# A change to a kernel

A Trainium2 kernel in raw Bass. Each change is traced through the code before it is run; then its result is given, and at the end why.

## The inputs

From the reference program:

~~~python
kernel_name = 'mk_conv_preact_d4_conv_nchw32_r4_824ed0'
~~~

The reference program's inputs, by name, type and shape:

~~~text
x: float32 [16, 32, 64, 64]
L0_conv_weights_r: float32 [4, 32, 32, 8, 16]
L0_conv_weights_i: float32 [4, 32, 32, 8, 16]
L1_conv_gain: float32 [1, 6]
L2_conv_weight: float32 [32, 32, 5, 5]
L3_conv_weights: float32 [32, 32, 64, 64]
~~~

## The kernel

This version passes the check below. Parts that the changes do not touch are left out, as marked.

~~~python
from contextlib import ExitStack
import numpy as np
import concourse.bass as bass
from concourse import mybir
F32 = mybir.dt.float32
F16 = mybir.dt.float16
I32 = mybir.dt.int32
ALU = mybir.AluOpType
ACT = mybir.ActivationFunctionType
AX = mybir.AxisListType
B, C, N = 16, 32, 64
P = 128
Q = B * C // P
IB = P // C
PIX = N * N
CH = 512
NCH = PIX // CH
ROWS = CH // N
SLOT = N // 2
KT = 16
K2 = 8
BAND = 50
L0_BLOCKS = [list(range(0, N - BAND - K2)), list(range(BAND, N - K2)), list(range(N - K2, N)),
             list(range(N - BAND - K2, N - BAND))]
L0_OFF = [0, 6, 12, 20]
KX = sum(len(b) for b in L0_BLOCKS)
SLOT_AT = [[8 * (f // 2) + 2 * k + f % 2 for k in range(4)] for f in range(SLOT // 4)]
PS = 8
NB = 6
KS = 5
# ... lines 31 to 34 left out
START = 32
# ... lines 36 to 47 left out
    kx = np.array(sum(L0_BLOCKS, []))
# ... lines 49 to 67 left out
    for half in range(2):
# ... lines 69 to 85 left out
    ky = np.minimum(y, PS - y).astype(np.float32)
# ... lines 87 to 110 left out
        high = out[k].astype(np.float16)
# ... lines 112 to 123 left out
class Program:
    def __init__(self, nc, ctx, ins, out):
        self.nc, self.ins, self.out, self.names = nc, ins, out, set()
        self.ctx = ctx
        self.X = self.sb(ctx, "X", [P, Q, PIX])
        self.ident = self.sb(ctx, "ident", [P, P])
        self.pair = self.sb(ctx, "pair", [P, P])
# ... lines 131 to 139 left out
        self.banks = ctx.enter_context(nc.psum_tensor("bank", [P, 8, CH], F32))
        self.psum = [self.banks[:, i] for i in range(8)]
        self.zero = self.sb(ctx, "zero", [P, 1])
        self.pace = self.sem("pace")
        self.kf = nc.dram_tensor("kf", (SLOT // 4, 2, P, C // IB, IB * N), F32, kind="Internal").ap()
        self.kf_stored = [self.sem(f"kf_stored{p}") for p in range(2)]
        self.xf = nc.dram_tensor("xf", (Q, 2, C, KT, KX * 2 * IB), F32, kind="Internal").ap()
    def sb(self, ctx, name, shape, dt=F32):
        return ctx.enter_context(self.nc.sbuf_tensor(name, shape, dt))
    def sem(self, name):
        assert name not in self.names
        self.names.add(name)
        return self.ctx.enter_context(self.nc.semaphore(name))
    def keep_warm(self, pe, n):
        for _ in range(n):
# ... lines 155 to 159 left out
        at = (NCH + 2) * q
# ... lines 161 to 168 left out
    def stats_stage(self, name, loads=(), copies=()):
        summed, read, deviation, done = (self.sem(f"{name}_{x}") for x in ("sum", "var", "dev", "norm"))
        gm, sm = self.gm, self.psum[0]
        const = self.sem(f"{name}_const")
        with self.nc.Block() as block:
            @block.sync
            def _(sp):
                for t, n in loads:
                    sp.dma_start(t[:], self.ins[n]).then_inc(const, 16)
                for to, of in copies:
                    sp.dma_start(to, of).then_inc(const, 16)
                if loads or copies:
                    sp.wait_ge(const, 16 * (len(loads) + len(copies)))
            @block.tensor
            def _(pe):
                pe.matmul(sm[:, 0:2 * Q], self.pair[:], self.st[:].rearrange("p q t -> p (q t)"),
                          start=True, stop=True).then_inc(summed, 1)
            @block.scalar
            def _(act):
                act.wait_ge(read, 4)
                act.activation(self.sd[:], self.var[:], ACT.Sqrt, bias=self.eps[:, 0:1]).then_inc(deviation, 1)
            @block.vector
            def _(dve):
                dve.wait_ge(summed, 1)
                dve.tensor_copy(gm[:].rearrange("p q t -> p (q t)"), sm[:, 0:2 * Q]).then_inc(read, 1)
                dve.wait_ge(read, 1)
                dve.tensor_tensor(self.var[:], gm[:, :, 0], gm[:, :, 0], ALU.mult).then_inc(read, 1)
                dve.wait_ge(read, 2)
                dve.tensor_tensor(self.var[:], gm[:, :, 1], self.var[:], ALU.subtract).then_inc(read, 1)
                dve.wait_ge(read, 3)
                dve.tensor_scalar(self.var[:], self.var[:], 0.0, None, ALU.max).then_inc(read, 1)
                dve.wait_ge(deviation, 1)
                dve.reciprocal(self.rstd[:], self.sd[:]).then_inc(done, 1)
                dve.wait_ge(done, 1)
                dve.scalar_tensor_tensor(self.shift[:], gm[:, :, 0], -1.0, self.rstd[:], ALU.mult, ALU.mult)
    def normalise(self, act, dst, q, c, ready, patches=False):
        to, of = dst[:, c * CH:(c + 1) * CH], self.X[:, q, c * CH:(c + 1) * CH]
        if patches:
            to = to.rearrange("p (a y x) -> p a y x", a=PS, x=PS)
            of = of.rearrange("p (y a x) -> p a y x", y=PS, x=PS)
        act.activation(to, of, ACT.Identity,
                       scale=self.rstd[:, bass.ds(q, 1)], bias=self.shift[:, bass.ds(q, 1)]).then_inc(ready, 1)
def kernel_spectra_stage(pr, loads, filt):
    nc, ps = pr.nc, pr.psum
    tiles = C // IB
    QUADS = SLOT // 4
    const, first, loaded = pr.sem("ks_const"), pr.sem("ks_first"), [[pr.sem(f"ks_load{p}{g}") for g in range(2)] for p in range(2)]
    x_loaded, layer_const = pr.sem("ks_x"), pr.sem("ks_layer_const")
    turned, rows_read = pr.sem("ks_turned"), pr.sem("ks_rows_read")
    made, made_read = pr.sem("ks_made"), pr.sem("ks_made_read")
    stored, step, eps = pr.kf_stored, pr.sem("ks_step"), pr.sem("ks_eps")
    x_groups = pr.ins["x"].rearrange("(q b) c h w -> q (b c) (h w)", b=IB)
# ... lines 221 to 227 stand in the diff
            @block.sync
            def _(sp):
                sp.dma_start(fw[:], pr.ins["ks_fw"]).then_inc(first, 16)
                def load(n, p):
                    for g in range(2):
                        at = slice(g * PIX // 2, (g + 1) * PIX // 2)
                        sp.dma_start(src[p][:].rearrange("p c m x -> p (c m x)")[:, at],
                                     pr.ins["L3_conv_weights"][n][:, at]).then_inc(loaded[p][g], 16)
                load(0, 0)
                for t, n in ((fh, "ks_fh"), (fh0, "ks_fh0"), (pr.ident, "ident"), (pr.pair, "pair")):
                    sp.dma_start(t[:], pr.ins[n]).then_inc(const, 16)
                load(1, 1)
                with sp.Fori(0, Q - 1) as i:
                    sp.dma_start(pr.X[:, i, :], x_groups[i]).then_inc(x_loaded, 16)
                    for p in range(2):
                        sp.wait_ge(turned, START + 8 * i + 4 * p + 4)
# ... lines 244 to 250 left out
            def _(pe):
                def transform_rows(n, p, m, nth):
                    for g in range(2):
                        if m == 0:
                            pe.wait_ge(loaded[p][g], 16 * nth + 16)
                        pe.wait_ge(rows_read, START + 8 * n + 4 * m + 2 * g - 2)
                        for c in range(C // 4):
                            for r in range(2):
                                at = slice(r * N, (r + 1) * N)
                                last = pe.matmul(ps[2 * g + r][:, c * N:(c + 1) * N], src[p][at, C // 4 * g + c, m], fw[at],
                                                 start=True, stop=True)
                        last.then_inc(turned, 1)
                def transform_columns(n, p, u):
                    if u == 0:
# ... lines 265 to 282 stand in the diff
                    for u in (0, 1):
                        transform_columns(n - 1, 1 - p, u)
                    transform_rows(n, p, 1, nth)
                    for u in (2, 3):
                        transform_columns(n - 1, 1 - p, u)
                pe.sem_inc(turned, START)
                pe.sem_inc(made, START)
# ... lines 290 to 293 left out
                with pe.Fori(0, tiles // 2 - 1) as i:
# ... lines 295 to 298 left out
                    transform_columns(tiles - 1, 1, u)
            @block.vector
            def _(dve):
# ... lines 302 to 307 stand in the diff
                        n = 2 * i + p
                        for m in range(2):
                            if p == 1:
# ... lines 311 to 313 left out
                                    pr.chunk_stats(dve, i, c, step)
                            if m == 0:
                                dve.wait_ge(made, START + 4 * n - 4)
# ... lines 317 to 324 stand in the diff
            @block.scalar
            def _(act):
                act.sem_inc(made_read, START)
                for p in range(2):
                    act.sem_inc(stored[p], START)
                with act.Fori(0, tiles // 2) as i:
                    for p in range(2):
                        n = 2 * i + p
                        act.wait_ge(stored[p], START + 32 * i)
                        for u in range(4):
                            act.wait_ge(made, START + 4 * n + u + 1)
# ... lines 336 to 339 left out
                        act.wait_ge(made_read, START + 4 * n + 4)
                        for part in range(2):
                            act.dma_start(pr.kf[:, part, :, n, :].rearrange("s p n -> p s n"),
                                          spec[p][:, :, part].rearrange("p s o k -> p s (o k)")).then_inc(stored[p], 16)
class Forward:
    AHEAD = 3
    RING = 4
    def __init__(self, pr, ctx, name, mats, slot_at, rows_by_act, normal_by):
        self.pr, self.slot_at = pr, slot_at
        self.S = len(slot_at)
        self.RW = 2 * 2 * 4 * self.S
        self.fw, self.fh, self.fh0 = mats
# ... lines 352 to 355 left out
        self.at = {u: n for n, u in enumerate(self.units)}
        self.rows_by = ["act" if j in rows_by_act else "dve" for j in range(NCH)]
        self.normal_by = normal_by
        self.turned, self.turned_read, self.high, self.made, self.kept = (
            pr.sem(f"{name}_{n}") for n in ("turned", "turned_read", "high", "made", "kept"))
        self.ready = {e: pr.sem(f"{name}_ready_{e}") for e in ("act", "dve", "pool")}
        self.rows_read = {e: pr.sem(f"{name}_rows_read_{e}") for e in ("act", "dve")}
        self.src = pr.sb(ctx, f"{name}_src", [P, self.RING, CH])
        self.th, self.tl = (pr.sb(ctx, f"{name}_{n}", [P, self.RING, CH], F16) for n in ("th", "tl"))
        self.rows = [pr.sb(ctx, f"{name}_rows{p}", [P, N, 2, 4 * self.S]) for p in range(2)]
    def normal_count(self, e, q, j):
        return sum(self.normal_by(*divmod(m, NCH)) == e for m in range(NCH * q + j + 1))
# ... lines 368 to 384 left out
        ps, width = self.pr.psum, self.fh.shape[-1]
        def product(to, h, l, m):
            pe.matmul(to, h, m[:, 0], start=True, stop=False)
            pe.matmul(to, h, m[:, 1], start=False, stop=False)
            return pe.matmul(to, l, m[:, 0], start=False, stop=True)
# ... lines 390 to 425 left out
        turned = 0
# ... lines 427 to 441 left out
        pr = self.pr
# ... lines 443 to 445 left out
        to, of = self.src[:, (NCH * q + j) % self.RING], pr.X[:, q, j * CH:(j + 1) * CH]
        scale, shift = pr.rstd[:, q:q + 1], pr.shift[:, q:q + 1]
# ... lines 448 to 453 left out
        ps, units = self.pr.psum, self.units
# ... lines 455 to 480 left out
        ps, units = self.pr.psum, self.units
# ... lines 482 to 501 left out
def l0_forward_stage(pr, filt, mats, xb, wb, w_loaded, xb_loaded, y):
    nc, ps = pr.nc, pr.psum
    negated, moved = pr.sem("f0_negated"), [pr.sem(f"f0_moved{g}") for g in range(2)]
    S = KT // 4
    with ExitStack() as ctx:
        def normal_by(q, j):
            return "dve" if j in ((0, 1) if q == 0 else (2,)) else "act" if j in ((2,) if q == 0 else (6,)) else "pool"
        fwd = Forward(pr, ctx, "f0", mats, [[S * k + s for k in range(4)] for s in range(S)], (1, 5), normal_by)
        size = 2 * S * KX * 2 * IB
        xm = [y.rearrange("p t x r b -> p (t x r b)")[:, g * size:(g + 1) * size].rearrange(
            "p (t s x r b) -> p t s x r b", t=2, s=S, x=KX, r=2) for g in range(2)]
        with nc.Block() as block:
            @block.sync
            def _(sp):
                for p in range(2):
                    sp.wait_ge(pr.kf_stored[p], START + 16 * (C // IB))
                for w in range(4):
                    for part, n in enumerate(("L0_conv_weights_r", "L0_conv_weights_i")):
                        to = (w % 2 * 2 + part) * C
                        sp.dma_start(wb[to:to + C, w // 2].rearrange("p o x y -> p (o x y)"),
# ... lines 522 to 560 stand in the diff
                    made = bank[:, 0:IB * 2 * KX].rearrange("p (b k r) -> p k r b", b=IB, r=2)
# ... lines 562 to 573 stand in the diff
                    fwd.normalise(pool, "pool", 0, j)
                for kind, q, i in fwd.units:
                    if kind == 0:
                        fwd.normalise(pool, "pool", *divmod(NCH * q + i + fwd.RING, NCH))
                    else:
                        pool.wait_ge(fwd.kept, S * q + i + 1)
# ... lines 580 to 585 stand in the diff
    used = [len(b) for b in L0_BLOCKS]
    PAIR = 4 * K2
    seq = pr.sem("m0_seq")
    with ExitStack() as ctx:
        scaled = pr.sb(ctx, "c2_scaled", [P, C, KS * KS])
        parts = [pr.sb(ctx, f"c2_part{i}", [P, C, KS * KS], F16) for i in range(2)]
        with nc.Block() as block:
# ... lines 593 to 599 stand in the diff
                            m = PAIR * t + (n + PAIR // 2 * (w % 2)) % PAIR
                            kt, x = m // K2, m % K2
                            if x >= used[w]:
                                continue
                            at = slice(w % 2 * 2 * C, (w % 2 + 1) * 2 * C)
                            last = pe.matmul(ps[m // 16][w * C:(w + 1) * C, m % 16 * 2 * B:(m % 16 + 1) * 2 * B],
                                             wb[at, w // 2, :, x, kt],
                                             xb[at, w // 2, :, kt, x].rearrange("p q r b -> p r q b"),
                                             start=True, stop=True)
                    last.then_inc(mixed, 1)
            def copy_out(copy, t, bank):
                for kt in (2 * bank, 2 * bank + 1):
                    for w in range(4):
                        copy(y[kt % 4 * C:(kt % 4 + 1) * C, t, L0_OFF[w]:L0_OFF[w] + used[w]].rearrange(
                            "p x r b -> p (x r b)"),
# ... lines 615 to 621 stand in the diff
                    dve.wait_ge(mixed, t + 1)
# ... lines 623 to 628 stand in the diff
                    act.wait_ge(mixed, t + 1)
                    copy_out(act.copy, t, 2 * t + 1)
            @block.gpsimd
            def _(pool):
                for p in range(2):
                    pool.wait_ge(pr.kf_stored[p], START + 16 * (C // IB))
                pool.memset(y[:, :, KX:].rearrange("p s x r b -> p s (x r b)"), 0.0)
def l0_inverse_stage(pr, y, mats, loads, copies):
    nc, ps = pr.nc, pr.psum
    HALVES = KT // 8
    G = N // 16
    turned, turned_read, made, made_read = (pr.sem(f"i0_{n}") for n in (
        "turned", "turned_read", "made", "made_read"))
    turned2, turned2_read, pixels, added, step, next_const = (pr.sem(f"i0_{n}") for n in (
        "turned2", "turned2_read", "pixels", "added", "step", "next_const"))
    mh, mw = mats
    with ExitStack() as ctx:
        cols = pr.sb(ctx, "i0_cols", [P, HALVES, 4, IB, C])
        rows = pr.sb(ctx, "i0_rows", [P, N, KT, 2])
# ... lines 648 to 650 left out
            def _(sp):
                for t, n in loads:
                    sp.dma_start(t[:], pr.ins[n]).then_inc(next_const, 16)
                for to, of in copies:
                    sp.dma_start(to, of).then_inc(next_const, 16)
                sp.wait_ge(next_const, 16 * (len(loads) + len(copies)))
# ... lines 657 to 714 left out
            def _(dve):
                for q in range(Q):
                    for phase in range(2):
                        n = 2 * q + phase
                        dve.wait_ge(pixels, n + 1)
                        for h in range(4):
                            c = 2 * h + phase
                            x = pr.X[:, q, c * CH:(c + 1) * CH]
                            dve.tensor_tensor(x, x, ps[4 + h][:], ALU.add).then_inc(added, 1)
                        for h in range(4):
                            dve.wait_ge(added, 4 * n + h + 1)
                            pr.chunk_stats(dve, q, 2 * h + phase, step)
                    pr.group_stats(dve, q, step)
# ... lines 728 to 755 left out
def l3_inverse_stage(pr, xm, mats):
    nc, ps = pr.nc, pr.psum
    SG = SLOT // 4
    turned, first, first_read, made, pixels, added, stored = (pr.sem(f"i3_{n}") for n in (
        "turned", "first", "first_read", "made", "pixels", "added", "stored"))
# ... lines 761 to 774 left out
            def _(sp):
                for c in range(NCH):
                    for q in range(Q):
                        sp.wait_ge(added, Q * c + q + 1)
                        at = slice(c * CH, (c + 1) * CH)
                        sp.dma_start(out_groups[q][:, at], pr.X[:, q, at]).then_inc(stored, 16)
                sp.wait_ge(stored, 16 * NCH * Q)
# ... lines 782 to 860 left out
            def _(act):
                for a in range(SLOT):
                    copy_turned(act, act.copy, 1, a)
                for k in range(SLOT):
                    copy_made(act, act.copy, 1, k)
def l1_edge_stage(pr, means, tables, edge, mm):
    nc, ps = pr.nc, pr.psum
    window, meant = (pr.sem(f"e1_{n}") for n in ("window", "meant"))
    seq, root, picked, spread = (pr.sem(f"e1_{n}") for n in ("seq", "root", "picked", "spread"))
    zeroed = pr.sem("e1_zeroed")
    gained, mask, mats = (pr.sem(f"e1_{n}") for n in ("gained", "mask", "mats"))
# ... lines 872 to 892 left out
            def _(sp):
                sp.dma_start(gain[:], pr.ins["L1_conv_gain"].rearrange("a n -> n a")).then_inc(gained, 16)
            @block.scalar
            def _(act):
                act.wait_ge(seq, 10)
                act.activation(g1[:], g2[:], ACT.Sqrt, bias=sq_eps[:, 0:1]).then_inc(root, 1)
                act.wait_ge(spread, 1)
                for q in range(Q // 2):
                    widen(act.copy, q)
# ... lines 902 to 995 left out
def l1_filter_stage(pr, mm, edge):
    nc, ps = pr.nc, pr.psum
    UNITS, AHEAD, POOL_AHEAD, RING = NCH * Q, 3, 6, 3
    ready = {e: pr.sem(f"p1_ready_{e}") for e in ("act", "dve", "pool")}
    squared = {e: pr.sem(f"p1_squared_{e}") for e in ("act", "dve")}
    turned, turned_read, filtered = (pr.sem(f"p1_{n}") for n in ("turned", "turned_read", "filtered"))
    scaled, finished, added, summed = (pr.sem(f"p1_{n}") for n in ("scaled", "finished", "added", "summed"))
# ... lines 1003 to 1129 left out
            def _(pool):
                for n in range(AHEAD):
                    normalise(pool, "pool", n)
                for n in range(UNITS):
                    pool.wait_ge(scaled, n + 1)
                    x = block_of(n)
                    pool.tensor_tensor(x, x, tmp[n % RING][:], ALU.add).then_inc(finished, 1)
                    normalise(pool, "pool", n + POOL_AHEAD)
class Filter5:
    def __init__(self, pr, ctx):
        self.pr = pr
        self.raw = pr.sb(ctx, "c2_raw", [P, C, KS * KS])
        self.high, self.low = (pr.sb(ctx, f"c2_{n}", [P, 3, 3, 4, C], F16) for n in ("w_high", "w_low"))
# ... lines 1143 to 1147 left out
        self.loaded, self.found, self.spread = (pr.sem(f"c2_{n}") for n in (
            "w_loaded", "w_found", "w_spread"))
# ... lines 1150 to 1153 left out
    def clear(self, dve):
        dve.memset(self.ones[:], 1.0)
        dve.memset(self.high[:], 0.0)
        dve.memset(self.low[:], 0.0)
# ... lines 1158 to 1170 left out
    def find_power(self, dve):
# ... lines 1172 to 1177 left out
        dve.wait_ge(self.found, 2)
        dve.tensor_scalar(power[:, 1:2].bitcast(I32), power[:, 0:1].bitcast(I32), 0x7F800000, None,
                          ALU.bitwise_and).then_inc(self.found, 1)
# ... lines 1181 to 1187 stand in the diff
        dve.wait_ge(seq, 1)
        dve.tensor_copy(parts[0][:].rearrange(flat), scaled[:].rearrange(flat)).then_inc(seq, 1)
# ... lines 1190 to 1205 stand in the diff
    conv, added, step, scales = (pr.sem(f"c2_{n}") for n in ("conv", "added", "step", "scales"))
    HALF = CH // HN
    TILES = IB * HN // HALF
    PADS = 9
    with ExitStack() as ctx:
# ... lines 1211 to 1213 left out
        with nc.Block() as block:
            def row_parity(b, p):
                return p // 2 if b % 2 == 0 else 1 - p // 2
            def parity(q, b, p):
                ry, cx = row_parity(b, p), p % 2
# ... lines 1219 to 1221 left out
            def pad(eng, copy, q, b):
                eng.wait_ge(ready[b], 4 * q + 4)
                for p in range(4):
                    at, ry = slice(p * C, (p + 1) * C), row_parity(b, p)
# ... lines 1226 to 1267 left out
            def _(pool):
                for b in range(IB):
                    pool.sem_inc(low[b], START)
                with pool.Fori(1, Q) as q:
                    for b in range(IB):
                        low_part(pool, q, b)
# ... lines 1274 to 1281 left out
                        def product(odd, oy, ky, kx, t, rows, start, stop):
                            b = 2 * pair + odd
                            w = ((filt.high, filt.high, filt.low), (filt.high_odd, filt.high_odd, filt.low_odd))[odd][t]
                            d = (rh, rl, rh)[t]
                            y, x = HALF * half + 2 - ky, 2 - kx
                            return pe.matmul(ps[2 * n + (oy + odd) % 2][2 * oy * C:2 * (oy + 1) * C, :],
                                             w[rows, ky, kx, 2 * oy:2 * oy + 2].rearrange("p o c -> p (o c)"),
                                             d[rows, q, b, y:y + HALF, x:x + HN], start=start, stop=stop)
# ... lines 1290 to 1304 left out
            def _(dve):
# ... lines 1306 to 1317 left out
                with dve.Fori(0, Q) as q:
                    for n in range(TILES // 2):
                        half = n // 2
                        if n == 2:
                            dve.wait_ge(added, START + 32 * q + 16)
# ... lines 1323 to 1326 left out
                        for odd, oy, ox in np.ndindex(2, 2, 2):
                            b = 2 * (n % 2) + odd
                            at = slice(b * C, (b + 1) * C)
                            o = 2 * oy + ox
                            x = pr.X[at, q, :].rearrange("p (y r x s) -> p y r x s", r=2, x=HN, s=2)[
                                :, HALF * half:HALF * half + HALF, oy, :, ox]
                            of = ps[2 * n + (oy + odd) % 2][o * C:(o + 1) * C, :]
                            dve.scalar_tensor_tensor(x, of.rearrange("p (y x) -> p y x", x=HN),
                                                     filt.power[at, 2:3], x, ALU.mult, ALU.add).then_inc(added, 1)
                    dve.wait_ge(added, START + 32 * q + 32)
# ... lines 1337 to 1343 stand in the diff
        fwd = Forward(pr, ctx, "f3", mats, SLOT_AT, (3, 7), normal_by)
# ... lines 1345 to 1352 stand in the diff
            @block.vector
            def _(dve):
                fwd.low_parts(dve)
            @block.scalar
            def _(act):
                fwd.high_parts(act, lambda q, s, bank: act.copy(
                    xm[:, s, :, :, IB * q:IB * q + IB], bank[:].rearrange("p (b r k) -> p k r b", b=IB, r=2)))
            @block.gpsimd
# ... lines 1361 to 1465 stand in the diff
def four_layers(nc, ins, out, stop=None):
    with ExitStack() as ctx:
        pr = Program(nc, ctx, ins, out)
        last_fwd, fwd_loads = matrices(pr, ctx, [(n, [P, 2, P]) for n in ("l3_fw16", "l3_fh16", "l3_fh016")], F16)
        last_inv, inv_loads = matrices(pr, ctx, [("l3_ih", [P, P]), ("l3_first", [P, P]), ("l3_iw", [P, 2 * N])])
        last_loads = fwd_loads + inv_loads
        with ExitStack() as first:
            filt = Filter5(pr, first)
            with ExitStack() as layer:
                fwd, fwd_loads = matrices(pr, layer, [("l0_fw", [P, 2, 4 * KT]), ("l0_fh", [P, 2, 2 * KX])], F16)
                inv, inv_loads = matrices(pr, layer, [("l0_ih", [P, P]), ("l0_iw", [P, N])])
                kernel_spectra_stage(pr, fwd_loads + inv_loads + last_loads, filt)
                pr.stats_stage("n0")
                y = pr.sb(layer, "l0_y", [P, KT // 4, P // 4, 2, B])
                with ExitStack() as inner:
                    w_loaded, xb_loaded = pr.sem("l0_weights"), pr.sem("l0_xb_loaded")
                    xb = pr.sb(inner, "l0_xb", [P, 2, Q, KT, K2, 2, IB])
# ... lines 1483 to 1490 left out
                l0_inverse_stage(pr, y, inv, mean_loads + table_loads, filt.odd_copies())
# ... lines 1492 to 1499 left out
            l2_stage(pr, filt)
        if stop == 2: return dump(pr)
# ... lines 1502 to 1512 stand in the diff
    with pr.nc.Block() as block:
        @block.sync
        def _(sp):
            og = pr.out.rearrange("(q b) c h w -> q (b c) (h w)", b=IB)
            for q in range(Q):
                sp.dma_start(og[q], pr.X[:, q, :]).then_inc(s, 16)
            sp.wait_ge(s, 64)
# ... lines 1520 to 1532 left out
~~~

## The check

Each version is built for the chip and then run in the instruction-level simulator with its race detector on. The run must end, and the outputs must be finite and agree with the reference within bounds. A version can fail by a data race, a semaphore race, a deadlock, NaN or inf, wrong values, a read of memory that it has not written, or a refusal by the build. The simulator fills memory that was never written with NaN and refuses most reads of bytes that still belong to an earlier tile.

## Change 1, to the kernel above

~~~diff
--- before.py
+++ after.py
@@ -221,7 +221,7 @@
     with ExitStack() as ctx:
         spec = [pr.sb(ctx, f"ks_spec{p}", [P, QUADS, 2, IB, N]) for p in range(2)]
         src = [pr.sb(ctx, f"ks_src{p}", [P, C // 2, 2, P]) for p in range(2)]
-        rows = [pr.sb(ctx, f"ks_rows{p}", [P, 2, 2 * SLOT, C]) for p in range(2)]
+        rows = [pr.sb(ctx, f"ks_rows{p}", [P, 2, 2 * QUADS + 4, 4 * C]) for p in range(2)]
         fw = pr.sb(ctx, "ks_fw", [P, N])
         fh, fh0 = (pr.sb(ctx, f"ks_{n}", [P, 2, P]) for n in ("fh", "fh0"))
         with nc.Block() as block:
@@ -265,18 +265,17 @@
                         pe.wait_ge(rows_read, START + 8 * n + 8)
                     pe.wait_ge(made_read, START + 4 * n + u - 1)
                     banks = [ps[4 + 2 * (u % 2) + j] for j in range(2)]
-                    def product(f, m, j, part, slots, mats):
-                        half, at = slice(j * N, (j + 1) * N), SLOT * part + 4 * f
-                        to = (f % 2 * 2 + m) * P
-                        return pe.matmul(banks[j][0:slots * C, to:to + P],
-                                         rows[p][half, m, at:at + slots].rearrange("p s c -> p (s c)"), mats[half, part],
-                                         start=part == 0, stop=part == 1)
+                    def product(f, m, j, part, at, mats, start, stop):
+                        half, to = slice(j * N, (j + 1) * N), (f % 2 * 2 + m) * P
+                        return pe.matmul(banks[j][:, to:to + P], rows[p][half, m, at], mats[half, part],
+                                         start=start, stop=stop)
                     for f in (2 * u, 2 * u + 1):
                         for m, part, j in np.ndindex(2, 2, 2):
-                            last = product(f, m, j, part, 4, fh)
-                    if u == 0:
-                        for m, part, j in np.ndindex(2, 2, 2):
-                            last = product(0, m, j, part, 1, fh0)
+                            at = QUADS * part + f if f else 2 * QUADS + 2 * part
+                            last = product(f, m, j, part, at, fh, part == 0, part == 1 and f > 0)
+                        if f == 0:
+                            for m, part, j in np.ndindex(2, 2, 2):
+                                last = product(0, m, j, part, 2 * QUADS + 2 * part + 1, fh0, False, part == 1)
                     last.then_inc(made, 1)
                 def tile(n, p, nth):
                     transform_rows(n, p, 0, nth)
@@ -302,6 +301,8 @@
                 dve.memset(pr.eps[:], GN_EPS).then_inc(eps, 1)
                 dve.memset(pr.zero[:], 0.0).then_inc(eps, 1)
                 filt.clear(dve)
+                for p in range(2):
+                    dve.memset(rows[p][:, :, 2 * QUADS:2 * QUADS + 4], 0.0)
                 dve.sem_inc(rows_read, START)
                 with dve.Fori(0, tiles // 2) as i:
                     for p in range(2):
@@ -317,8 +318,13 @@
                             for g in range(2):
                                 dve.wait_ge(turned, START + 4 * n + 2 * m + g + 1)
                                 for r in range(2):
-                                    dve.tensor_copy(rows[p][:, m, :, C // 2 * g + r:C // 2 * (g + 1):2],
-                                                    ps[2 * g + r][:].rearrange("p (c n) -> p n c", n=N)
+                                    of = ps[2 * g + r][:].rearrange("p (c t n) -> p t c n", t=2, n=SLOT)
+                                    to = rows[p][:, m].rearrange("p f (c s) -> p f c s", s=4)[
+                                        :, :, C // 2 * g + r:C // 2 * (g + 1):2]
+                                    dve.tensor_copy(to[:, 0:2 * QUADS],
+                                                    ps[2 * g + r][:].rearrange("p (c f s) -> p f c s", c=C // 4, s=4))
+                                    dve.tensor_copy(to[:, 2 * QUADS:2 * QUADS + 3:2, :, 1:4], of[:, :, :, 1:4])
+                                    dve.tensor_copy(to[:, 2 * QUADS + 1:2 * QUADS + 4:2, :, 0], of[:, :, :, 0]
                                                     ).then_inc(rows_read, 1)
                     pr.group_stats(dve, i, step)
                 filt.find_largest(dve)
@@ -522,39 +528,35 @@
                                      pr.ins[n][w].rearrange("i o x y -> i (o x y)")).then_inc(w_loaded, 16)
                 for q in range(Q - 1):
                     sp.wait_ge(negated, S * q + S)
-                    for part in range(2):
-                        for k in range(4):
-                            sp.dma_start(pr.xf[q, part, :, S * k:S * k + S].rearrange("c k n -> c (k n)"),
-                                         xm[q % 2][k * C:(k + 1) * C, part].rearrange("p s k r b -> p (s k r b)")
-                                         ).then_inc(moved[q % 2], 16)
-                    sp.wait_ge(moved[q % 2], 128 * (q // 2) + 128)
+                    for k in range(4):
+                        sp.dma_start(pr.xf[q, :, :, S * k:S * k + S].rearrange("t c k n -> c t (k n)"),
+                                     xm[q % 2][k * C:(k + 1) * C].rearrange("p t s k r b -> p t (s k r b)")
+                                     ).then_inc(moved[q % 2], 16)
+                    sp.wait_ge(moved[q % 2], 64 * (q // 2) + 64)
                     for w in range(4):
-                        for part in range(2):
-                            to = (w % 2 * 2 + part) * C
-                            n = len(L0_BLOCKS[w])
-                            sp.dma_start(xb[to:to + C, w // 2, q, :, 0:n].rearrange("c k x r b -> c k (x r b)"),
-                                         pr.xf[q, part, :, :, L0_OFF[w] * 2 * IB:(L0_OFF[w] + n) * 2 * IB]
-                                         ).then_inc(xb_loaded, 16)
+                        to = w % 2 * 2 * C
+                        n = len(L0_BLOCKS[w])
+                        sp.dma_start(xb[to:to + 2 * C, w // 2, q, :, 0:n].rearrange("c k x r b -> c k (x r b)"),
+                                     pr.xf[q].rearrange("t c k n -> (t c) k n")[
+                                         :, :, L0_OFF[w] * 2 * IB:(L0_OFF[w] + n) * 2 * IB]).then_inc(xb_loaded, 16)
             @block.tensor
             def _(pe):
                 filt.spread_largest(pe)
                 fwd.products(pe)
-            def last_group(eng, copy, blocks):
+            def last_group(eng, copy, pieces):
                 eng.wait_ge(negated, S * Q)
-                for w in blocks:
+                for piece in pieces:
+                    w, part, k = piece // 8, piece // 4 % 2, piece % 4
                     n = len(L0_BLOCKS[w])
-                    for part in range(2):
-                        to = (w % 2 * 2 + part) * C
-                        for k in range(4):
-                            copy(xb[to:to + C, w // 2, Q - 1, S * k:S * k + S, 0:n].rearrange(
-                                "c s x r b -> c s (x r b)"),
-                                xm[(Q - 1) % 2][k * C:(k + 1) * C, part, :, L0_OFF[w]:L0_OFF[w] + n].rearrange(
-                                    "c s x r b -> c s (x r b)"))
+                    to = (w % 2 * 2 + part) * C
+                    copy(xb[to:to + C, w // 2, Q - 1, S * k:S * k + S, 0:n].rearrange("c s x r b -> c s (x r b)"),
+                         xm[(Q - 1) % 2][k * C:(k + 1) * C, part, :, L0_OFF[w]:L0_OFF[w] + n].rearrange(
+                             "c s x r b -> c s (x r b)"))
             @block.scalar
             def _(act):
                 def keep(q, s, bank):
                     if s == 0 and q >= 2:
-                        act.wait_ge(moved[q % 2], 128 * (q // 2))
+                        act.wait_ge(moved[q % 2], 64 * (q // 2))
                     if s == 0 and q == 0:
                         for p in range(2):
                             act.wait_ge(pr.kf_stored[p], START + 16 * (C // IB))
@@ -562,12 +564,12 @@
                     act.copy(xm[q % 2][:, 0, s], made)
                     return act.copy(xm[q % 2][:, 1, s, :, 1, :], made[:, :, 0, :])
                 fwd.high_parts(act, keep)
-                last_group(act, act.copy, (0, 1))
+                last_group(act, act.copy, range(0, 11))
             @block.vector
             def _(dve):
                 filt.find_power(dve)
                 fwd.low_parts(dve)
-                last_group(dve, dve.tensor_copy, (2, 3))
+                last_group(dve, dve.tensor_copy, range(11, 24))
             @block.gpsimd
             def _(pool):
                 for j in range(fwd.RING):
@@ -580,6 +582,7 @@
                         pool.tensor_tensor(xm[q % 2][:, 1, i, :, 0, :],
                                            pr.zero[:].unsqueeze(2).broadcast_to([P, KX, IB]),
                                            xm[q % 2][:, 0, i, :, 1, :], ALU.subtract).then_inc(negated, 1)
+                last_group(pool, pool.tensor_copy, range(24, 32))
 def l0_mix_stage(pr, filt, xb, wb, w_loaded, xb_loaded, y):
     nc, ps = pr.nc, pr.psum
     mixed = pr.sem("m0_mixed")
@@ -593,7 +596,7 @@
             @block.tensor
             def _(pe):
                 pe.wait_ge(w_loaded, 16 * 8)
-                pe.wait_ge(xb_loaded, 16 * 8 * (Q - 1))
+                pe.wait_ge(xb_loaded, 16 * 4 * (Q - 1))
                 for t in range(KT // 4):
                     for n in range(PAIR):
                         for w in range(4):
@@ -615,7 +618,9 @@
                             ps[bank][w * C:(w + 1) * C, kt % 2 * CH // 2:kt % 2 * CH // 2 + used[w] * 2 * B])
             @block.vector
             def _(dve):
-                filt.lay_out(dve, scaled, parts, seq)
+                filt.split(dve, scaled, parts, seq)
+                dve.wait_ge(seq, 2)
+                filt.lay_out(dve.tensor_copy, filt.high, parts[0])
                 for p in range(2):
                     dve.wait_ge(pr.kf_stored[p], START + 16 * (C // IB))
                 for t in range(KT // 4):
@@ -623,6 +628,8 @@
                     copy_out(dve.tensor_copy, t, 2 * t)
             @block.scalar
             def _(act):
+                act.wait_ge(seq, 3)
+                filt.lay_out(act.copy, filt.low, parts[1])
                 for p in range(2):
                     act.wait_ge(pr.kf_stored[p], START + 16 * (C // IB))
                 for t in range(KT // 4):
@@ -1181,7 +1188,7 @@
         dve.wait_ge(self.found, 3)
         dve.tensor_scalar(power[:, 2:3], power[:, 1:2], 1.0 / (W_UP * X_UP), None, ALU.mult)
         dve.reciprocal(power[:, 3:4], power[:, 1:2])
-    def lay_out(self, dve, scaled, parts, seq):
+    def split(self, dve, scaled, parts, seq):
         flat = "p o y -> p (o y)"
         dve.tensor_scalar(scaled[:].rearrange(flat), self.raw[:].rearrange(flat), self.power[:, 3:4], W_UP,
                           ALU.mult, ALU.mult).then_inc(seq, 1)
@@ -1190,16 +1197,14 @@
         dve.wait_ge(seq, 2)
         dve.tensor_tensor(parts[1][:].rearrange(flat), scaled[:].rearrange(flat), parts[0][:].rearrange(flat),
                           ALU.subtract).then_inc(seq, 1)
-        dve.wait_ge(seq, 3)
+    def lay_out(self, copy, to, of):
         def taps(d):
             k = [k for k in range(3) if 0 <= d + 2 * k < KS]
             return slice(k[0], k[-1] + 1), slice(d + 2 * k[0], d + 2 * k[-1] + 1, 2)
-        for to, of in zip((self.high, self.low), parts):
-            for ry, cx, oy, ox in np.ndindex(2, 2, 2, 2):
-                at = slice((2 * ry + cx) * C, (2 * ry + cx + 1) * C)
-                (ky, jy), (kx, jx) = taps(oy - ry), taps(ox - cx)
-                dve.tensor_copy(to[at, ky, kx, 2 * oy + ox, :],
-                                of[at].rearrange("c o (y x) -> c y x o", x=KS)[:, jy, jx, :])
+        for ry, cx, oy, ox in np.ndindex(2, 2, 2, 2):
+            at = slice((2 * ry + cx) * C, (2 * ry + cx + 1) * C)
+            (ky, jy), (kx, jx) = taps(oy - ry), taps(ox - cx)
+            copy(to[at, ky, kx, 2 * oy + ox, :], of[at].rearrange("c o (y x) -> c y x o", x=KS)[:, jy, jx, :])
 def l2_stage(pr, filt):
     nc, ps = pr.nc, pr.psum
     ready, padded, high, low = ([pr.sem(f"c2_{n}{b}") for b in range(IB)] for n in ("ready", "padded", "high", "low"))
@@ -1337,7 +1342,7 @@
                     for c in range(NCH // 2, NCH):
                         pr.chunk_stats(dve, q, c, step)
                     pr.group_stats(dve, q, step)
-def l3_forward_stage(pr, mats, xm, kf, loaded):
+def l3_forward_stage(pr, mats, xm, kf0, loaded0, xp0, zeroed):
     with ExitStack() as ctx:
         def normal_by(q, j):
             return "dve" if q == 0 and j < 2 else "act" if q == 0 and j == 2 else "pool"
@@ -1345,8 +1350,7 @@
         with pr.nc.Block() as block:
             @block.sync
             def _(sp):
-                for g in range(len(kf)):
-                    load_kernel_spectra(sp, pr, kf[g], g, loaded[g])
+                load_kernel_spectra(sp, pr, kf0, 0, 0, loaded0)
             @block.tensor
             def _(pe):
                 fwd.products(pe)
@@ -1361,105 +1365,128 @@
             def _(pool):
                 for m in range(NCH * Q):
                     fwd.normalise(pool, "pool", *divmod(m, NCH))
-def load_kernel_spectra(sp, pr, to, g, loaded):
-    i, p = divmod(g, 2)
-    for j in range(2):
-        at = (2 * p + j) * C
-        sp.dma_start(to[:, j].rearrange("p o k -> p (o k)"),
-                     pr.kf[2 * i:2 * i + 2, :, at:at + C].rearrange("s t c n k -> (s t) c (n k)")).then_inc(loaded, 16)
-def l3_mix_stage(pr, xm, kf, loaded):
+                    if m == NCH:
+                        pool.memset(xp0[0:2 * C, :, :, 1], 0.0).then_inc(zeroed, 1)
+                    if m == 2 * NCH:
+                        pool.memset(xp0[2 * C:P, :, :, 0], 0.0).then_inc(zeroed, 1)
+def load_kernel_spectra(sp, pr, to, i, pair, loaded):
+    of = pr.kf.rearrange("(i f) t (c s) n k -> i (f t c) s (n k)", f=2, s=4)
+    sp.dma_start(to[:].rearrange("p j o k -> p j (o k)"), of[i, :, 2 * pair:2 * pair + 2]).then_inc(loaded, 16)
+def l3_mix_stage(pr, xm, kf0, loaded, xp0, zeroed):
     nc, ps = pr.nc, pr.psum
-    PAIRS = SLOT // 4
-    UNITS = 2 * PAIRS
+    PAIRS = SLOT // 8
+    UNITS = 4
     H = N // 2
     staged, copied, mixed, mixed_read, fix = (pr.sem(f"m3_{n}") for n in (
         "staged", "copied", "mixed", "mixed_read", "fix"))
-    zeroed = [pr.sem(f"m3_zeroed{p}") for p in range(2)]
     with ExitStack() as ctx:
-        xp = [pr.sb(ctx, f"m3_xp{p}", [P, 2, H, 2, 2 * B]) for p in range(2)]
-        kf = kf + [pr.sb(ctx, "m3_kf2", [P, 2, C, N])]
-        def spectrum(u, j, s2):
-            g, half = divmod(u, 2)
-            at = (2 * (g % 2) + j) * C
-            return xm[at:at + C, 2 * (g // 2) + s2, H * half:H * half + H]
-        def real(u, j, s2):
-            return xp[u % 2][2 * s2 * C:(2 * s2 + 1) * C, j, :, s2]
-        def imaginary(u, j, s2):
-            return xp[u % 2][(2 * s2 + 1) * C:(2 * s2 + 2) * C, j, :, s2]
-        def clear(eng, half):
-            eng.memset(xp[half][0:2 * C, :, :, 1], 0.0)
-            return eng.memset(xp[half][2 * C:P, :, :, 0], 0.0)
+        kf = [kf0, pr.sb(ctx, "m3_kf1", [P, 2, C, N])]
+        by_act = ((1, 1),)
+        xp = [xp0, pr.sb(ctx, "m3_xp1", [P, 2, H, 2, 2 * B])]
+        def spectrum(i, l, j, s2):
+            at = (2 * (l // 2) + j) * C
+            return xm[at:at + C, 2 * i + s2, H * (l % 2):H * (l % 2) + H]
+        def real(l, j, s2):
+            return xp[l % 2][2 * s2 * C:(2 * s2 + 1) * C, j, :, s2]
+        def imaginary(l, j, s2):
+            return xp[l % 2][(2 * s2 + 1) * C:(2 * s2 + 2) * C, j, :, s2]
         with nc.Block() as block:
             @block.sync
             def _(sp):
-                load_kernel_spectra(sp, pr, kf[2], 2, loaded[2])
-                for g in range(3, PAIRS):
-                    sp.wait_ge(mixed, 2 * (g - 3) + 2)
-                    load_kernel_spectra(sp, pr, kf[g % 3], g, loaded[g % 3])
-            @block.gpsimd
-            def _(pool):
-                for half in range(2):
-                    clear(pool, half).then_inc(zeroed[half], 1)
+                load_kernel_spectra(sp, pr, kf[1], 0, 1, loaded[1])
+                with sp.Fori(1, PAIRS) as i:
+                    for p in range(2):
+                        sp.wait_ge(mixed, START + UNITS * i + 2 * p - 2)
+                        load_kernel_spectra(sp, pr, kf[p], i, p, loaded[p])
             @block.vector
             def _(dve):
-                for u in range(UNITS):
-                    if u >= 2:
-                        dve.wait_ge(mixed, u - 1)
+                def stage(i, l, to_act=()):
                     for j in range(2):
-                        dve.tensor_copy(real(u, j, 0), spectrum(u, j, 0).rearrange("p k r b -> p k (r b)"))
+                        dve.tensor_copy(real(l, j, 0), spectrum(i, l, j, 0).rearrange("p k r b -> p k (r b)"))
                         for s2 in range(2):
-                            of, to = spectrum(u, j, s2), imaginary(u, j, s2)
+                            if (j, s2) in to_act:
+                                continue
+                            of, to = spectrum(i, l, j, s2), imaginary(l, j, s2)
                             dve.tensor_copy(to[:, :, B:2 * B], of[:, :, 0, :])
                             last = dve.tensor_scalar(to[:, :, 0:B], of[:, :, 1, :], -1.0, None, ALU.mult)
-                    if u < 2:
+                    return last
+                for l in range(UNITS):
+                    if l >= 2:
+                        dve.wait_ge(mixed, START + l - 1)
+                    last = stage(0, l, by_act if l == 0 else ())
+                    if l < 2:
                         last.then_inc(fix, 1)
-                        dve.wait_ge(fix, u + 1)
-                        dve.memset(real(u, 0, 0)[:, 0, B:2 * B], 0.0)
-                        dve.memset(imaginary(u, 0, 0)[:, 0, 0:B], 0.0)
-                        last = dve.tensor_copy(imaginary(u, 0, 0)[:, 0, B:2 * B], xm[0:C, 0, H * u, 1, :])
+                        dve.wait_ge(fix, l + 1)
+                        dve.memset(real(l, 0, 0)[:, 0, B:2 * B], 0.0)
+                        dve.memset(imaginary(l, 0, 0)[:, 0, 0:B], 0.0)
+                        last = dve.tensor_copy(imaginary(l, 0, 0)[:, 0, B:2 * B], xm[0:C, 0, H * l, 1, :])
                     last.then_inc(staged, 1)
+                with dve.Fori(1, PAIRS) as i:
+                    for l in range(UNITS):
+                        dve.wait_ge(mixed, START + UNITS * i + l - 1)
+                        stage(i, l).then_inc(staged, 1)
             @block.tensor
             def _(pe):
+                pe.sem_inc(mixed, START)
                 pr.keep_warm(pe, 16)
-                for u in range(UNITS):
-                    g, half = divmod(u, 2)
-                    if u < 2:
-                        pe.wait_ge(zeroed[u], 1)
-                    if half == 0:
-                        pe.wait_ge(loaded[g % 3], 32 * (g // 3) + 32)
-                    pe.wait_ge(staged, u + 1)
-                    pe.wait_ge(copied, u + 1)
-                    if u >= 2:
-                        pe.wait_ge(mixed_read, u - 1)
-                    pe.sem_inc(pr.pace, 1)
-                    for m in range(H):
-                        for j in range(2):
-                            at = (2 * (g % 2) + j) * C
-                            last = pe.matmul(ps[4 * half + m // 8][at:at + C, m % 8 * N:(m % 8 + 1) * N],
-                                             kf[g % 3][:, j, :, H * half + m],
-                                             xp[half][:, j, m].rearrange("p s n -> p (s n)"),
-                                             start=True, stop=True)
-                    last.then_inc(mixed, 1)
+                pe.wait_ge(zeroed, 2)
+                with pe.Fori(0, PAIRS) as i:
+                    for l in range(UNITS):
+                        p, half = l // 2, l % 2
+                        if half == 0:
+                            pe.wait_ge(loaded[p], 16 * i + 16)
+                        pe.wait_ge(staged, UNITS * i + l + 1)
+                        pe.wait_ge(copied, UNITS * i + l + 1)
+                        pe.wait_ge(mixed_read, START + UNITS * i + l - 1)
+                        pe.sem_inc(pr.pace, 1)
+                        for m in range(H):
+                            for j in range(2):
+                                at = (2 * p + j) * C
+                                last = pe.matmul(ps[4 * half + m // 8][at:at + C, m % 8 * N:(m % 8 + 1) * N],
+                                                 kf[p][:, j, :, H * half + m],
+                                                 xp[half][:, j, m].rearrange("p s n -> p (s n)"),
+                                                 start=True, stop=True)
+                        last.then_inc(mixed, 1)
             @block.scalar
             def _(act):
-                def read(u):
-                    act.wait_ge(mixed, u + 1)
-                    g, half = divmod(u, 2)
-                    at = slice(g % 2 * 2 * C, (g % 2 + 1) * 2 * C)
+                act.sem_inc(mixed_read, START)
+                def stage(i, l):
+                    for j in range(2):
+                        c = act.copy(real(l, j, 1), spectrum(i, l, j, 1).rearrange("p k r b -> p k (r b)"))
+                    c.then_inc(copied, 1)
+                def read(i, l):
+                    act.wait_ge(mixed, START + UNITS * i + l + 1)
+                    p, half = l // 2, l % 2
                     for m in range(4):
+                        at = slice(p * 2 * C, (p + 1) * 2 * C)
                         k = H * half + 8 * m
-                        c = act.copy(xm[at, g // 2 * 2:g // 2 * 2 + 2, k:k + 8].rearrange("p s k r b -> p k s (r b)"),
+                        c = act.copy(xm[at, bass.ds(2 * i, 2), k:k + 8].rearrange("p s k r b -> p k s (r b)"),
                                      ps[4 * half + m][at, :].rearrange("p (k s n) -> p k s n", s=2, n=2 * B))
                     c.then_inc(mixed_read, 1)
-                for u in range(UNITS):
-                    if u >= 2:
-                        act.wait_ge(mixed, u - 1)
-                    for j in range(2):
-                        c = act.copy(real(u, j, 1), spectrum(u, j, 1).rearrange("p k r b -> p k (r b)"))
-                    c.then_inc(copied, 1)
-                    if u:
-                        read(u - 1)
-                read(UNITS - 1)
+                for l in range(UNITS):
+                    if l >= 2:
+                        act.wait_ge(mixed, START + l - 1)
+                    if l == 0:
+                        for j, s2 in by_act:
+                            of, to = spectrum(0, l, j, s2), imaginary(l, j, s2)
+                            act.copy(to[:, :, B:2 * B], of[:, :, 0, :])
+                            act.activation(to[:, :, 0:B], of[:, :, 1, :], ACT.Copy, scale=-1.0)
+                    if l == 1:
+                        act.wait_ge(zeroed, 2)
+                        for at, s2 in ((slice(0, 2 * C), 1), (slice(2 * C, P), 0)):
+                            act.copy(xp[1][at, :, :, s2], xp[0][at, :, :, s2])
+                    stage(0, l)
+                    if l:
+                        read(0, l - 1)
+                with act.Fori(1, PAIRS) as i:
+                    for l in range(UNITS):
+                        act.wait_ge(mixed, START + UNITS * i + l - 1)
+                        stage(i, l)
+                        if l:
+                            read(i, l - 1)
+                        else:
+                            read(i - 1, UNITS - 1)
+                read(PAIRS - 1, UNITS - 1)
 def matrices(pr, ctx, shapes, dt=F32):
     tiles = [pr.sb(ctx, f"c_{n}", shape, dt) for n, shape in shapes]
     return tiles, [(t, n) for t, (n, _) in zip(tiles, shapes)]
@@ -1502,11 +1529,12 @@
         with ExitStack() as layer:
             xm = pr.sb(layer, "xm", [P, SLOT // 4, N, 2, B])
             with ExitStack() as inner:
-                kf = [pr.sb(inner, f"m3_kf{p}", [P, 2, C, N]) for p in range(2)]
-                loaded = [pr.sem(f"m3_load{p}") for p in range(3)]
+                kf0 = pr.sb(inner, "m3_kf0", [P, 2, C, N])
+                xp0 = pr.sb(inner, "m3_xp0", [P, 2, N // 2, 2, 2 * B])
+                loaded, zeroed = [pr.sem(f"m3_load{p}") for p in range(2)], pr.sem("m3_zeroed")
                 pr.stats_stage("n3")
-                l3_forward_stage(pr, last_fwd, xm, kf, loaded)
-                l3_mix_stage(pr, xm, kf, loaded)
+                l3_forward_stage(pr, last_fwd, xm, kf0, loaded[0], xp0, zeroed)
+                l3_mix_stage(pr, xm, kf0, loaded, xp0, zeroed)
             l3_inverse_stage(pr, xm, last_inv)
 def dump(pr):
     s = pr.sem("dump")
~~~

### Trace

1. Hunks in order.
- `ks_rows{p}`: shape becomes [P, 2, 20, 128] with QUADS = 8.
- Columns product: whole-quad stationary operands, explicit start/stop, and f = 0 split over row indices 16..19, in banks 4..7.
- DVE memset of indices 16..19.
- DVE row copies: one becomes three per (g, r).
- `l0_forward_stage`: DMAs merged over `part`, `moved` counts 64, last group cut in 32 pieces over act, dve and pool.
- `l0_mix_stage`: `xb_loaded` 64·(Q−1); the layout of the filter is split between dve and act.
- `l3_forward_stage`: loads kf0 and zeroes xp0.
- `load_kernel_spectra`: one DMA, with partition order (c s).
- `l3_mix_stage`: Fori loops, two kf buffers, START offsets.
- `four_layers`: kf0, xp0 and the semaphores.

2. Sizes. Old rows: 2·64·32·4 = 16384 bytes; new: 2·20·128·4 = 20480, so 8 KiB more over two buffers. The total cannot be formed from the printed lines.

3. Layout of the rows. A stationary operand is `rows[p][half, m, at]`, 64 partitions by 128 columns, so the output partition is the column index. The view `"p f (c s) -> p f c s"` makes that 4c + s. Does the reader agree? `load_kernel_spectra` uses `t (c s) n k -> i (f t c) s (n k)`. Strides: c is 4·2048, t is 128·2048 = 32·(4·2048), f is twice t, so the merge is regular. Partition f·64 + t·32 + c equals the old (s t) c. The selection `2 * pair:2 * pair + 2` gives j. The reader agrees.

4. The three DVE copies, at g = 0, r = 0. `to` is rows[p][:, m] viewed [P, 20, 32, 4], sliced on c by 0:16:2, giving [P, 20, 8, 4]. `to[:, 0:2 * QUADS]` is [P, 16, 8, 4]. The source is `rearrange("p (c f s) -> p c f s", c=C // 4, s=4)`: c = 8, s = 4, f = 512/32 = 16, so [P, 8, 16, 4]. The two shapes differ: 16×8×4 against 8×16×4. The element counts are both 512.

5. Are the other two copies matched? `of` is `"p (c t n) -> p t c n"` = [P, 2, 8, 32]. `of[:, :, :, 1:4]` is [P, 2, 8, 3], and `to[:, 16:19:2, :, 1:4]` takes indices 16 and 18, also [P, 2, 8, 3]. `of[:, :, :, 0]` is [P, 2, 8], and `to[:, 17:20:2, :, 0]` is [P, 2, 8]. Both match, so only the first is transposed.

6. What follows from step 4? If the operands were streamed by count, element number e of the source has c = e//64, f = e//4 mod 16; the destination has f = e//32, c = e//4 mod 8. At e = 32 the source is c 0, f 8, while the destination is f 1, c 0. Quad 1 would receive the row of quad 8, so kernel spectra come out scrambled. If shapes are compared, the instruction is refused. The printed code pays for equal shapes throughout: `gm[:].rearrange("p q t -> p (q t)")` against `sm[:, 0:2 * Q]`, and `spectrum(...).rearrange("p k r b -> p k (r b)")` against a three-dimensional `real`. Those flattenings have no purpose if only counts mattered. The old row copy was [P, 64, 8] on both sides. The Trainium skill does not say what the builder compares.

7. Accumulation of f = 0, u = 0. Bank j, columns m·128. The order is m 0 part 0 start, m 0 part 1, m 1 part 0 start, m 1 part 1, then the fh0 products with start False. Both m share `banks[j]`. The Trainium skill's PSUM page states that a starting matmul clears the written bits of the whole 2 KiB bank in its quadrants. So the m 1 start clears the m 0 columns' bits, and the fh0 product at m 0, part 0 overwrites instead of adding. The fh sum for s = 1..3 at m 0 is lost and becomes zero. f = 1 comes later and starts again in columns 256 and up, with nothing pending. This is a fault on its own.

8. The memset of rows 16..19 has no increment of its own, and the later copies rewrite parts of it on DVE. Two copies on, the nearest wait is on `turned`, reached through PE after `dve.sem_inc(rows_read, START)`. Whether that orders the memset's completion depends on what `sem_inc` does after engine work. PE's reads follow later DVE completions. This place is possible, not certain.

9. l0 counts. Four DMAs of 16 give 64 per q; q = 2 waits 64·1 + 64 = 128 on `moved[0]`, and keep at q = 2 waits 64. `xb_loaded` is 4·16·3 = 192, matching the mix. Pieces 0..10, 11..23, 24..31 cover 32. The pool part waits `negated` = S·Q first, so cross-core reads are ordered.

10. Filter layout. seq reaches 3: dve waits 2 for parts[0], act waits 3 for parts[1]. The targets differ (high, low).

11. l3 mix. Unit 0: PE waits `zeroed` 2, loaded 16, staged 1, copied 1, mixed_read START − 1. Unit 1: xp[1] zeros are copied by act before `copied` reaches 2. The (1, 1) imaginary block by act precedes `copied` 1. i = 1: sp waits START + 2 for kf[0], meaning units 0 and 1 are done; START + 4 for kf[1]. loaded needs 32, the second DMA. PE at i = 1, l = 0 waits mixed_read START + 3, which act reaches after reading unit 2. At i = 1, l = 0, act waits START + 3, stages, then reads unit 3. Last: i = 3, l = 3 waits mixed_read START + 14, read inside the loop at l = 3 (unit 14). No cycle appears.

12. Weighing. Two faults stand on the printed lines: the copy of step 4, whose operand shapes disagree, and the cleared bits of step 7. The first is met while the kernel is being built if shapes are compared, as the care taken with every other copy suggests; otherwise it leads to finite wrong values. The memset ordering ranks below. The forecast is a refusal by the build, with wrong values as the alternative.

Verdict before the run: the build refuses it (chance of passing: 4 in 100).

### Result

The version failed with a data race.

~~~text
RaceCondition: Single-core race (core 0)
WRITE(ks_rows0) without proper synchronization with prior op WRITE(ks_rows0) which is DVE instruction #6, but this WRITE is only synchronized with DVE instructions through #0.
Prior Instruction I-799 : DVE Memset out=[dt.float32@ks_rows0_set+2048:[[5120, 128], [2560, 2], [1, 512]]] mode=Const constant=0 
Current Instruction I-818 : DVE TensorCopy out=[dt.float32@ks_rows0_set+2049:[[5120, 128], [256, 2], [8, 8], [1, 3]]] in=[dt.float32@bank_set+1:[[4096, 128], [32, 2], [64, 8], [1, 3]]] 
~~~

## Trying a fix

Step 8 found it: I-799, DVE #6, clears indices 16 to 19 of `ks_rows0`; I-818 rewrites part of them while synchronized only through #0. Both memsets need a completion wait before the copies. The lost sums of step 7, which the race hid, are mended too.

~~~diff
--- before.py
+++ after.py
@@ -218,4 +218,5 @@
     made, made_read = pr.sem("ks_made"), pr.sem("ks_made_read")
     stored, step, eps = pr.kf_stored, pr.sem("ks_step"), pr.sem("ks_eps")
+    cleared = pr.sem("ks_cleared")
     x_groups = pr.ins["x"].rearrange("(q b) c h w -> q (b c) (h w)", b=IB)
     with ExitStack() as ctx:
@@ -271,10 +272,11 @@
                                          start=start, stop=stop)
                     for f in (2 * u, 2 * u + 1):
-                        for m, part, j in np.ndindex(2, 2, 2):
-                            at = QUADS * part + f if f else 2 * QUADS + 2 * part
-                            last = product(f, m, j, part, at, fh, part == 0, part == 1 and f > 0)
-                        if f == 0:
-                            for m, part, j in np.ndindex(2, 2, 2):
-                                last = product(0, m, j, part, 2 * QUADS + 2 * part + 1, fh0, False, part == 1)
+                        for m in range(2):
+                            for part, j in np.ndindex(2, 2):
+                                at = QUADS * part + f if f else 2 * QUADS + 2 * part
+                                last = product(f, m, j, part, at, fh, part == 0, part == 1 and f > 0)
+                            if f == 0:
+                                for part, j in np.ndindex(2, 2):
+                                    last = product(0, m, j, part, 2 * QUADS + 2 * part + 1, fh0, False, part == 1)
                     last.then_inc(made, 1)
                 def tile(n, p, nth):
@@ -303,5 +305,6 @@
                 filt.clear(dve)
                 for p in range(2):
-                    dve.memset(rows[p][:, :, 2 * QUADS:2 * QUADS + 4], 0.0)
+                    dve.memset(rows[p][:, :, 2 * QUADS:2 * QUADS + 4], 0.0).then_inc(cleared, 1)
+                dve.wait_ge(cleared, 2)
                 dve.sem_inc(rows_read, START)
                 with dve.Fori(0, tiles // 2) as i:
~~~

Both memsets now complete before the copies and before `rows_read` receives START, which closes the WAW pair in `ks_rows0`. Each m finishes its fh and fh0 products before the next start clears the bank's written bits. The patch adds one semaphore and no buffer space. The remaining risk is a fault that the race hid, in the element order of the first row copy or in the `l3_mix_stage` loops. Chance of passing: 77 in 100.

The patched version failed with a data race.

~~~text
RaceCondition: Serialization hazard (Pool instruction with Q7 core 4 writing SBUF partitions 64-79 then Pool instruction with Q7 core 0 writing SBUF partitions 64-79): the earlier instruction is Pool instruction #120 and engine Pool is only synchronized with Pool instructions through #116 when the current instruction issues; two Q7 cores both reading, or both writing, the same 16 SBUF partitions at the same time can corrupt data and hang the Pool engine (seen on trn2 hardware). Make the Pool engine wait for the earlier instruction's completion before it issues the current one.
Earlier instruction:
[cut]
~~~

### A second try, on top of the first

The race of I-799 and I-818 is gone, and a fault that it hid now shows. The message, cut after its first part, has core 4 and then core 0 write partitions 64-79: an instruction that starts at partition 0, then one that starts at 64. That fits `xp0[2 * C:P, :, :, 0]`, a line of the change in `l3_forward_stage`. The RING of 4 likely makes normalisation m wait for the use of m - 4, so at m = 16 Pool knows #116, of m = 12, and not #120, of m = 16. The normalisation of m = 17 would meet the memset likewise. So that the same cores serve both, this memset starts at partition 0. The added half is rewritten by `real` and `imaginary` before PE reads it. The other memset already starts at 0.

~~~diff
--- before.py
+++ after.py
@@ -1372,5 +1372,5 @@
                         pool.memset(xp0[0:2 * C, :, :, 1], 0.0).then_inc(zeroed, 1)
                     if m == 2 * NCH:
-                        pool.memset(xp0[2 * C:P, :, :, 0], 0.0).then_inc(zeroed, 1)
+                        pool.memset(xp0[:, :, :, 0], 0.0).then_inc(zeroed, 1)
 def load_kernel_spectra(sp, pr, to, i, pair, loaded):
     of = pr.kf.rearrange("(i f) t (c s) n k -> i (f t c) s (n k)", f=2, s=4)
~~~

With both Pool memsets and the normalisations starting at partition 0, core k always serves the same 16 partitions, so neither the pair before the memset nor the pair after it conflicts. The count of `zeroed` stays 2 and no space is added. The extra zeros land in the first half before `l3_mix_stage` begins, and the DVE copies there replace all of them. What remains is a hidden fault in the mix loops or in the values. Chance of passing: 82 in 100.

The patched version passed the check.

The runs bear out both repairs: the first race was no longer reported once the DVE wait was in, and the Pool hazard was no longer reported once the memset started at partition 0. The regrouping of step 7 was never run alone, so the runs do not prove it was needed, and the patched version was not run on a chip. The reading of #116 and #120 guessed at left-out lines. The patch cures both faults. It adds one wait on DVE, and the Pool memset writes extra zeros.

## Why change 1 failed

A queue's order is not completion: by the first message, a later DVE write to the same bytes needs an explicit drain, or a wait that shows the earlier DVE instruction complete, through its own increment or that of a later compute instruction of the same engine. The PSUM page agrees that an increment belongs on the producing engine instruction. Before the change no memset touched the rows; the copies alone wrote them.

The second message gives another rule: Pool's cores are counted from an operand's start partition, so two unsynchronized instructions must not have different cores both read, or both write, the same 16 partitions. Before the change the memsets that start at 2C stood in `l3_mix_stage`, in a block whose other Pool memsets cover partitions 0 to 63. The change put one among the normalisations, which cover all partitions.

Harm on a chip is unclear for the DVE pair. The Vector page measures stale same-engine reads, removed by one intervening DVE op. Here the second memset and the first copy intervene, and the pair is two writes, while that measurement is of a read after a write. The hazard of two Pool cores on the same 16 partitions is real on trn2.

The trace in hindsight. Step 8 had the right pair of lines but closed it as "possible, not certain", leaning on what `sem_inc` does. The conflicting access was the second copy on DVE itself, in the first trip.

The refusal by the build inferred in steps 6 and 12 is false, because the failing version was built and got past the first row copy. The patched version passed with that copy unchanged, so the scrambling of step 6 does not hold either: right values need the source in the order of the destination, [P, 16, 8, 4], which the reading in step 4 denied. The claim of steps 4 and 5 that this copy is transposed falls with it.

Step 7 looks right by the PSUM page. No run tested it alone, since the race stopped the version before values were compared. The patched version does not have this fault, because `for m in range(2)` now finishes the fh and `fh0` products of one m before the next start. The old kernel was protected because its `fh0` group began with its own start.

Step 11 has a small slip at its end: `mixed_read` reaches START + 14 when act reads unit 13, at i = 3, l = 2, not unit 14 at l = 3. The conclusion that no cycle appears does not depend on it.

The trace listed that `l3_forward_stage` zeroes xp0, but did not ask which Pool core serves which partitions there. It asked about cores only for the last group, in step 9.

To carry over. When a memset is added ahead of later writes to the same bytes on the same engine in raw Bass, check that a wait or an explicit drain shows it complete before the first overlapping write, the wait through an increment on the memset or on a later compute instruction of the same engine. A separate `sem_inc` after it did not count here. When a Pool instruction is moved among others with no completion wait between them, check that no 16 partitions are read by two different cores, or written by two, counting the cores from each operand's start partition.
